# A change to a kernel

A Trainium2 kernel in raw Bass. Each change is traced through the code before it is run; then its result is given, and at the end why.

## The inputs

From the reference program:

~~~python
kernel_name = 'mk_vit_tower_cls_d1_tok_img768_r4_c4f0d3'
~~~

The reference program's inputs, by name, type and shape:

~~~text
x: float32 [64, 3, 224, 224]
cls_tok: float32 [1, 1, 192]
L0_tok_conv_w: float32 [3, 192, 768]
L0_tok_class_emb: float32 [3, 192]
L0_tok_pos_emb: float32 [3, 197, 192]
L0_tok_M_diag: float32 [576]
L0_tok_M_a: float32 [576, 64]
L0_tok_M_b: float32 [64, 192]
L0_tok_ln_w: float32 [192]
L0_tok_ln_b: float32 [192]
L0_attn_A_log: float32 [192, 16]
L0_attn_D_param: float32 [192]
L0_attn_W_bc: float32 [192, 32]
L0_attn_W_dt: float32 [192, 48]
L0_attn_W_dtp: float32 [48, 192]
L0_attn_b_dt: float32 [192]
L0_attn_rms_scale: float32 [192]
L0_ffn_enc_w: float32 [192, 64]
L0_ffn_enc_b: float32 [64]
L0_ffn_sw_w: float32 [64, 8]
L0_ffn_sw_b: float32 [8]
L0_ffn_w1: float32 [8, 192, 64]
L0_ffn_b1: float32 [8, 64]
L0_ffn_w2: float32 [8, 64, 192]
L0_ffn_b2: float32 [8, 192]
~~~

## The kernel

This version passes the check below. Parts that the changes do not touch are left out, as marked.

~~~python
import math
import concourse.bass as bass
from concourse import mybir
from contextlib import ExitStack
FP32 = mybir.dt.float32
BF16 = mybir.dt.bfloat16
ALU = mybir.AluOpType
ACT = mybir.ActivationFunctionType
AXIS = mybir.AxisListType
B, CH, IMG = 64, 3, 224
P, HP = 16, 14
D, N, R, NM = 192, 16, 48, 3
RANK, E, ER = 64, 8, 64
SEQ = HP * HP + 2
HT = SEQ // 2
PAIRS = B // 2
T = 2
DB = 64
K3 = D // DB
W = D + 2 * N
SEG = SEQ + 1
G = N // 2
BW = K3 * SEG
GW = 2 * BW
PH = P // 2
KR = CH * P
KP = 64 + KR
HC = E * ER // 128
MC = 2 * NM
LN_EPS = 1e-5
RMS_EPS = 1e-6
CLAMP_MID = (10.0 + 0.0001) / 2.0
CLAMP_HALF = (10.0 - 0.0001) / 2.0
MASK = float(2.0 ** 60)
ZEROS_LOADS = 5
ZEROS_FIRST = 12
ZEROS_ALL = ZEROS_FIRST + 2
FOLD_MIXED = 3 + MC
FOLD_SPREAD = FOLD_MIXED + 14
FOLD_ALL = FOLD_SPREAD + 7
class Signal:
    def __init__(self, sem, steps):
        self.sem, self.steps = sem, steps
    def at(self, pair, k=None):
        return self.sem, pair * self.steps + (self.steps if k is None else k)
def first(pair):
    return isinstance(pair, int) and pair == 0
def alive(pair):
    return not isinstance(pair, int) or 0 <= pair < PAIRS
def build_program(nc, x, cls_tok, conv_w, class_emb, pos_emb, M_diag, M_a, M_b, ln_w, ln_b, A_log, D_param,
# ... lines 51 to 53 left out
    with ctx:
        def sb(name, shape, dt=FP32):
            return ctx.enter_context(nc.sbuf_tensor(name, shape, dt))
        def pb(name, shape, dt=FP32):
            return ctx.enter_context(nc.psum_tensor(name, shape, dt))
        def signal(name, steps):
            return Signal(ctx.enter_context(nc.semaphore(name)), steps)
        idn = sb("idn", [128, 128])
# ... lines 62 to 67 left out
        w_eff = sb("w_eff", [KP, PH, D])
        tok_bias = sb("tok_bias", [HT, 2, D])
        lnw = sb("lnw", [HT, 2, D])
        lnb = sb("lnb", [HT, 2, D])
        dpar = sb("dpar", [HT, 2, D])
        rms_t = sb("rms_t", [HT, D])
        bdt_t = sb("bdt_t", [HT, 2, D])
        wp = sb("wp", [128, K3, W])
        a_bias = sb("a_bias", [128, K3, N])
        w1_s = sb("w1_s", [128, 2, E * ER])
# ... lines 78 to 80 left out
        b2_s = sb("b2_s", [E, D])
        br_t = sb("br_t", [HT, E])
        x_img = sb("x_img", [KP, T, SEQ * P])
        y_tok = sb("y_tok", [HT, 4 * D])
        bn6 = sb("bn6", [HT, 4, 6])
        mv1 = sb("mv1", [HT, 4, 2])
        mv2 = sb("mv2", [HT, 4, 2])
        mv3 = sb("mv3", [HT, 4, 2])
        six_count = sb("six_count", [HT, 4])
        bn6b = sb("bn6b", [HT, 4, 6])
        bn6c = sb("bn6c", [HT, 4, 6])
        neg_mean = sb("neg_mean", [HT, 4])
        shift = sb("shift", [HT, 4])
        rs1 = sb("rs1", [HT, 2, 4])
        rs2 = sb("rs2", [HT, 2, 4])
        rs3 = sb("rs3", [HT, 2, 4])
        h_tok = sb("h_tok", [HT, 4 * D])
        xn = sb("xn", [HT, 4 * D])
        hres = sb("hres", [HT, 2, 4 * D])
        xnT = sb("xnT", [128, 3, SEG])
        xd = sb("xd", [HT, 4 * D])
        nx = sb("nx", [HT, 4 * D])
        ex = sb("ex", [HT, 4 * D])
        lnu = sb("lnu", [HT, 4 * D])
        rem = sb("rem", [HT, 4 * D])
        sp_t = xd
        ms = sb("ms", [HT, 3, 4])
        dn, lnd = ex, lnu
        bcq = sb("bcq", [HT, 2, 3, T * N])
# ... lines 110 to 124 left out
        h2 = sb("h2", [HT, 4 * D])
        x2 = sb("x2", [HT, 4 * D])
# ... lines 127 to 162 left out
        front_ps = pb("front_ps", [128, 2, 512])
# ... lines 164 to 166 left out
        def tile(t, m):
            return t.rearrange("p (j k t d) -> p j t k d", j=2, k=K3, t=T)[:, m % 2, m // 2]
        def rows_of(t, m):
            return t[:, m * D:(m + 1) * D]
        def by_image(t):
            return t.rearrange("p (a t d) -> p t a d", a=2 * K3, t=T)
        def over_images(t):
            return t.rearrange("p j (k d) -> p (j k) d", k=K3).unsqueeze(1).broadcast_to([HT, T, 2 * K3, DB])
        weights_in = signal("weights_in", 0)
# ... lines 176 to 178 left out
        consts_set = signal("consts_set", 0)
        x_in = [signal(f"x_in{t}", 2 * CH * 16) for t in range(T)]
        out_stored = signal("out_stored", T * 16)
        tokens_pe = signal("tokens_pe", 4)
        tok_stats = signal("tok_stats", 10)
        tok_rstd = signal("tok_rstd", 2)
        h_ready = signal("h_ready", 17)
        h_rstd = signal("h_rstd", 2)
        xn_ready = signal("xn_ready", 4)
        hres_ready = signal("hres_ready", 2)
        xnT_pe = signal("xnT_pe", 2)
        xnT_act = signal("xnT_act", 2)
        proj_pe = signal("proj_pe", 4)
        proj_dve = signal("proj_dve", 11)
        softplus_act = signal("softplus_act", 3)
        softplus_pool = signal("softplus_pool", 1)
        softplus_dve = signal("softplus_dve", 3)
        rms_act = signal("rms_act", 6)
        delta_dve = signal("delta_dve", 4)
# ... lines 198 to 214 left out
        h2_dve = signal("h2_dve", 12)
        h2_rstd = signal("h2_rstd", 2)
        x2_act = signal("x2_act", 8)
# ... lines 218 to 231 left out
        SETUP_LOADS = []
        @block.sync
        def _(sp):
            n = [0]
            def load(dst, src, columns=False):
                sp.dma_start(dst, src, allow_slow_non_contiguous=columns).then_inc(weights_in.sem, 16)
                n[0] += 1
            def load_x(p, t):
                if not first(p):
                    sp.wait_ge(*tokens_pe.at(p - 1, 2 * t + 2))
                for half in range(2):
                    for c in range(CH):
                        row = 64 * half + P * c
                        dst = x_img[row:row + P, t, 2 * P:].rearrange("p (h w) -> p h w", h=HP)
                        sp.dma_start(dst[:, :, 0:IMG - PH * half], x_v[p * T + t, c, :, :, PH * half:]) \
                          .then_inc(x_in[t].sem, 16)
            def store(p):
                sp.wait_ge(*out_dve.at(p))
                for t in range(T):
                    sp.dma_start(out_v[p, t], o_t[:, 2 * t * D:2 * (t + 1) * D].rearrange("p (j d) -> p j d", j=2)) \
                      .then_inc(out_stored.sem, 16)
# ... lines 253 to 278 left out
            for j in range(2):
                load(lnw[j == 0:HT, j, :], ln_w.partition_broadcast(HT - (j == 0)))
                load(lnb[j == 0:HT, j, :], ln_b.partition_broadcast(HT - (j == 0)))
                load(dpar[:, j, :], D_param.partition_broadcast(HT))
                load(bdt_t[:, j, :], b_dt.partition_broadcast(HT))
            load(lnb[0:1, 0, :], cls_tok[0, :, :])
            load(rms_t[:, :], rms_scale.partition_broadcast(HT))
            load(w2_s[:, :, :], w2.rearrange("(c e) r d -> (e r) c d", e=2))
            load(b1_s[:, :], b1.rearrange("(c e) r -> (e r) c", e=2), columns=True)
            load(b2_s[:, :], b2)
# ... lines 289 to 293 left out
            def iteration(q):
                if alive(q - 2):
                    store(q - 2)
                for t in range(T):
                    if alive(q + 3):
                        load_x(q + 3, t)
# ... lines 300 to 307 left out
        def _(pool):
            for view in (pos_s[0:1, 0, :], cls_s, lnw[0:1, 0, :], lnb[0:1, 0, :], x_img[:, :, :], w_eff[:, :, :],
                         xnT[:, :, 0:1], gT[:, :, 0:1], bT[:, :, :], cT[:, :, :], qT[:, :, :],
                         bcq[:, :, :, :]):
                nc.gpsimd.memset(view, 0.0).then_inc(zeros_set.sem, 1)
            pool.wait_ge(fold_dve.sem, FOLD_ALL)
            nc.gpsimd.memset(a_ring[:, :, :].rearrange("p g (k w) -> p (g k) w", w=SEG)[:, :, 0:1], 0.0) \
                .then_inc(zeros_set.sem, 1)
            nc.gpsimd.memset(v_buf[:, :, 0:1], 0.0).then_inc(zeros_set.sem, 1)
            def z_sum(q, g):
                pool.wait_ge(*v_dve.at(q, g + 1))
                if not (first(q) and g < 2):
                    pool.wait_ge(*scan_dve.at(q, g - 1))
                nc.gpsimd.tensor_tensor(z_buf[:, g % 2, :], v_buf[:, g % 2, 1:1 + GW], v_buf[:, g % 2, 0:GW], ALU.add) \
                    .then_inc(z_pool.sem, 1)
            def state_sum(q, g, par):
                pool.wait_ge(*p_dve.at(q, g + 1))
                pr = p_buf[:, g % 2, :]
                for u in range(2):
                    if not (first(q) and g == 0 and u == 0):
                        pool.wait_ge(*y_pool.at(q, 2 * g + u))
                    nc.gpsimd.tensor_tensor(acc[:, par, :], acc[:, par, :], p_buf[:, g % 2, u * BW:(u + 1) * BW],
                                            ALU.add).then_inc(y_pool.sem, 1)
            def softplus_rest(p):
                pool.wait_ge(*softplus_dve.at(p, 1))
                nc.gpsimd.tensor_tensor(rem[:, :], ex[:, :], rem[:, :], ALU.subtract).then_inc(softplus_pool.sem, 1)
            def residual(p, par):
                pool.wait_ge(*xn_ready.at(p))
                if not (isinstance(p, int) and p < 2):
                    pool.wait_ge(*h2_dve.at(p - 2, 2))
                nc.gpsimd.tensor_tensor(by_image(hres[:, par, :]), by_image(xn[:, :]), over_images(dpar[:, :, :]), ALU.mult) \
                    .then_inc(hres_ready.sem, 1)
                pool.wait_ge(*hres_ready.at(p, 1))
                nc.gpsimd.tensor_tensor(hres[:, par, :], hres[:, par, :], h_tok[:, :], ALU.add) \
                    .then_inc(hres_ready.sem, 1)
            def iteration(q, par):
                for g in range(G):
                    if alive(q) and g + 1 < G:
                        z_sum(q, g + 1)
                    if alive(q + 1) and g + 1 == G:
                        z_sum(q + 1, 0)
                    if alive(q):
                        state_sum(q, g, par)
                    if alive(q + 1) and g == 1:
                        softplus_rest(q + 1)
                    if alive(q + 1) and g == 2:
                        residual(q + 1, 1 - par)
            for q in (-1, 0, 1):
                iteration(q, q % 2)
            with pool.Fori(0, (PAIRS - 4) // 2) as i:
                iteration(i * 2 + 2, 0)
                iteration(i * 2 + 3, 1)
            for q in range(PAIRS - 2, PAIRS):
                iteration(q, q % 2)
        @block.scalar
        def _(act):
            act.wait_ge(fold_dve.sem, FOLD_ALL)
            def rstd(p, stats, mv, rs, done):
                act.wait_ge(*stats.at(p))
                nc.scalar.activation(rs[:, 0, :], mv[:, :, 1], ACT.Ln, bias=eps[0:HT, 0:1]).then_inc(done.sem, 1)
                act.wait_ge(*done.at(p, 1))
                nc.scalar.activation(rs[:, 1, :], rs[:, 0, :], ACT.Exp, scale=-0.5).then_inc(done.sem, 1)
            def xnT_copy(p):
                if not first(p):
                    act.wait_ge(*g_dve.at(p - 1))
                act.wait_ge(*xnT_pe.at(p))
                nc.scalar.activation(xnT[:, 0:2, 1:], front_ps[:, 0, 0:2 * SEQ].rearrange("p (k w) -> p k w", k=2),
                                     ACT.Copy).then_inc(xnT_act.sem, 1)
                nc.scalar.activation(xnT[:, 2, 1:], front_ps[:, 1, 0:SEQ], ACT.Copy).then_inc(xnT_act.sem, 1)
            def softplus(p):
                act.wait_ge(*proj_dve.at(p, 2))
                if not first(p):
                    act.wait_ge(*clamp_act.at(p - 1))
                nc.scalar.activation(nx[:, :], xd[:, :], ACT.Abs).then_inc(softplus_act.sem, 1)
                act.wait_ge(*softplus_act.at(p, 1))
                nc.scalar.activation(ex[:, :], nx[:, :], ACT.Exp, scale=-1.0).then_inc(softplus_act.sem, 1)
                act.wait_ge(*softplus_act.at(p, 2))
                nc.scalar.activation(lnu[:, :], ex[:, :], ACT.Ln, bias=1.0).then_inc(softplus_act.sem, 1)
            def rms(p):
                act.wait_ge(*softplus_dve.at(p))
                for m in range(4):
                    nc.scalar.activation(tile(rem[:, :], m), tile(sp_t[:, :], m), ACT.Square, accum_out=ms[:, 0, m:m + 1]) \
                        .then_inc(rms_act.sem, 1)
                act.wait_ge(*rms_act.at(p, 4))
                nc.scalar.activation(ms[:, 1, :], ms[:, 0, :], ACT.Ln, scale=1.0 / D, bias=eps[0:HT, 1:2]) \
                    .then_inc(rms_act.sem, 1)
                act.wait_ge(*rms_act.at(p, 5))
                nc.scalar.activation(ms[:, 2, :], ms[:, 1, :], ACT.Exp, scale=-0.5).then_inc(rms_act.sem, 1)
            def clamp(p):
                act.wait_ge(*delta_dve.at(p))
                nc.scalar.activation(nx[:, :], dn[:, :], ACT.Tanh, scale=1.0 / CLAMP_HALF, bias=eps[0:HT, 2:3]) \
                    .then_inc(clamp_act.sem, 1)
                nc.scalar.preload_act_table_set("natural_log_exp_and_others")
                act.wait_ge(*clamp_act.at(p, 1))
                nc.scalar.activation(lnd[:, :], nx[:, :], ACT.Ln, scale=CLAMP_HALF, bias=eps[0:HT, 3:4]) \
                    .then_inc(clamp_act.sem, 1)
            def lnd_copy(p):
                act.wait_ge(*lnd_pe.at(p))
                if not first(p):
                    act.wait_ge(*a_act.at(p - 1))
                ab = front_ps[:, 0, 0:2 * SEQ].rearrange("p (k w) -> p k w", k=2)
                tail = front_ps[:, 1, 0:SEQ]
                nc.scalar.activation(sqT[:, 0:2, :], ab, ACT.Exp, scale=0.5).then_inc(lnd_act.sem, 1)
                nc.scalar.activation(sqT[:, 2, :], tail, ACT.Exp, scale=0.5).then_inc(lnd_act.sem, 1)
                nc.scalar.activation(ldT[:, 0:2, :], ab, ACT.Copy).then_inc(lnd_act.sem, 1)
                nc.scalar.activation(ldT[:, 2, :], tail, ACT.Copy).then_inc(lnd_act.sem, 1)
            def decays(p, g):
                if g == 0:
                    act.wait_ge(*lnd_act.at(p))
                if not first(p):
                    act.wait_ge(*scan_dve.at(p - 1, g + 1))
                for u in range(2):
                    for k in range(K3):
                        col = (u * K3 + k) * SEG
                        nc.scalar.activation(a_ring[:, g, col + 1:col + SEG], ldT[:, k, :], ACT.Tanh, scale=-0.5,
                                             bias=a_bias[:, k, 2 * g + u:2 * g + u + 1]).then_inc(a_act.sem, 1)
            def x2_normalise(p):
                rstd(p, h2_dve, mv3, rs3, h2_rstd)
                act.wait_ge(*h2_rstd.at(p))
                for m in range(4):
                    nc.scalar.activation(shift[:, m:m + 1], rs3[:, 1, m:m + 1], ACT.Copy, scale=neg_mean[:, m:m + 1]) \
                        .then_inc(x2_act.sem, 1)
                if not first(p):
                    act.wait_ge(*out_stored.at(p - 1))
                for m in range(4):
                    act.wait_ge(*x2_act.at(p, m + 1))
                    nc.scalar.activation(rows_of(x2, m).rearrange("p (k d) -> p k d", k=K3), tile(h2[:, :], m), ACT.Identity,
                                         scale=rs3[:, 1, m:m + 1], bias=shift[:, m:m + 1]).then_inc(x2_act.sem, 1)
            def x2T_copy(p):
                act.wait_ge(*x2T_pe.at(p))
                nc.scalar.activation(x2T[:, 0, :], back_ps[:, 0, 0:T * SEQ], ACT.Copy).then_inc(x2T_act.sem, 1)
                nc.scalar.activation(x2T[0:DB, 1, :], back_ps[0:DB, 1, 0:T * SEQ], ACT.Copy).then_inc(x2T_act.sem, 1)
            def route_exp(p):
                act.wait_ge(*route_dve.at(p))
                nc.scalar.activation(er[:, :, :], lg[:, :, :], ACT.Exp).then_inc(route_act.sem, 1)
            def hidden(p, c):
                act.wait_ge(*hid_pe.at(p, c + 1))
                nc.scalar.activation(hid[:, c, :], back_ps[:, c % 2, 0:T * SEQ], ACT.Gelu, bias=b1_s[:, c:c + 1]) \
                    .then_inc(hid_act.sem, 1)
            def iteration(q):
# ... lines 448 to 458 left out
                if back:
                    x2T_copy(q - 1)
                if tok:
                    rstd(q + 2, tok_stats, mv1, rs1, tok_rstd)
                if front:
                    lnd_copy(q + 1)
                if back:
                    route_exp(q - 1)
                if tok:
                    rstd(q + 2, h_ready, mv2, rs2, h_rstd)
                nc.scalar.preload_act_table_set("gelu_and_others")
                for g in range(G):
                    if front:
# ... lines 472 to 484 left out
        def _(pe):
# ... lines 486 to 524 left out
            nc.tensor.matmul(back_ps[0:DB, 1, E:2 * E], encT[:, 128:D], sw_s, start=True, stop=True)
            nc.tensor.matmul(b_ps[0:HT, 0, 0:E], encb_r, sw_s, start=True, stop=True).then_inc(fold_pe.sem, 1)
            pe.wait_ge(fold_dve.sem, FOLD_ALL)
            def tokens(p, m):
                t, j = m // 2, m % 2
                if j == 0:
                    pe.wait_ge(*x_in[t].at(p))
                if m == 0 and not first(p):
                    pe.wait_ge(*proj_dve.at(p - 1, 4))
                for px in range(PH):
                    pixels = x_img[:, t, j * HT * P:(j + 1) * HT * P].rearrange("p (s x) -> p x s", x=P)
                    last = nc.tensor.matmul(front_ps[0:HT, t, j * D:(j + 1) * D], pixels[:, px, :], w_eff[:, px, :],
                                            start=px == 0, stop=px == PH - 1)
                last.then_inc(tokens_pe.sem, 1)
            def to_channels(src, dst, done):
                for k in range(K3):
                    for j in range(2):
                        col = j * T * D + k * 128
                        last = nc.tensor.transpose(dst[:, k // 2, (k % 2) * SEQ + j * HT:(k % 2) * SEQ + (j + 1) * HT],
                                                   src[:, col:col + 128], idn[0:HT, 0:HT])
                    if k:
                        last.then_inc(done.sem, 1)
            def xn_transpose(p):
                pe.wait_ge(*xn_ready.at(p))
                if not first(p):
                    pe.wait_ge(*lnd_act.at(p - 1))
                to_channels(xn, front_ps, xnT_pe)
            def project(p, m):
                if m == 0:
                    pe.wait_ge(*xnT_act.at(p))
                t, j = m // 2, m % 2
                rows, cols = slice(t * DB, (t + 1) * DB), slice(1 + j * HT, 1 + (j + 1) * HT)
                for k in range(K3):
                    last = nc.tensor.matmul(front_ps[0:HT, t, j * W:(j + 1) * W], xnT[rows, k, cols], wp[rows, k, :],
                                            start=k == 0, stop=k == K3 - 1)
                last.then_inc(proj_pe.sem, 1)
            def bc_transpose(p):
                pe.wait_ge(*proj_dve.at(p))
                if alive(p + 1):
                    pe.wait_ge(*tok_stats.at(p + 1, 1))
                for j in range(2):
                    for k in range(3):
                        last = nc.tensor.transpose(front_bf[0:96, k * 256 + j * 100:k * 256 + j * 100 + HT],
                                                   split[:, j, k, :, :].rearrange("p s n -> p (s n)"), idb[0:HT, 0:HT])
                last.then_inc(bc_pe.sem, 1)
            def lnd_transpose(p):
                pe.wait_ge(*clamp_act.at(p))
                pe.wait_ge(*bc_dve.at(p))
                to_channels(lnd, front_ps, lnd_pe)
            def dot_fill(q, par):
                pe.wait_ge(*bc_dve.at(q))
                nc.tensor.matmul(b_ps[:, 0, 0:SEG], dpick[:, :], qT[:, par, 0:SEG], start=True, stop=True) \
                    .then_inc(dot_pe.sem, 1)
            def group_fill(bank, rows, g, par):
                for u in range(2):
                    last = nc.tensor.matmul(bank[:, u * SEG:(u + 1) * SEG], pick[:, 2 * g + u, :], rows[:, par, 0:SEG],
                                            start=True, stop=True)
                return last
            def b_fill(q, g, par):
                if g == 0:
                    pe.wait_ge(*acc_dve.at(q))
                elif g >= 2:
                    pe.wait_ge(*v_dve.at(q, g - 1))
                group_fill(b_ps[:, g % 2, :], bT, g, par).then_inc(b_pe.sem, 1)
            def c_fill(q, g, par):
                if not (first(q) and g < 2):
                    pe.wait_ge(*p_dve.at(q, g - 1))
                group_fill(c_ps[:, g % 2, :], cT, g, par).then_inc(c_pe.sem, 1)
# ... lines 593 to 601 left out
            def x2_transpose(p):
                pe.wait_ge(*x2_act.at(p))
                for k, rows in enumerate((128, DB)):
                    for m in range(4):
                        last = nc.tensor.transpose(back_ps[0:rows, k, m * HT:(m + 1) * HT],
                                                   x2[:, m * D + 128 * k:m * D + 128 * k + rows], idn[0:HT, 0:HT])
                    last.then_inc(x2T_pe.sem, 1)
            def by_channels(o, columns, weights, last):
                nc.tensor.matmul(o, columns(0, 128), weights(0, 128), start=True, stop=False)
                return nc.tensor.matmul(o, columns(1, DB), weights(1, DB), start=False, stop=last)
            def logits(p):
                pe.wait_ge(*x2T_act.at(p))
                for m in range(4):
                    done = by_channels(back_ps[0:HT, m // 2, (m % 2) * E:(m % 2 + 1) * E],
                                       lambda k, rows: x2T[0:rows, k, m * HT:(m + 1) * HT],
                                       lambda k, rows: wr[0:rows, k, :], True)
                done.then_inc(logit_pe.sem, 1)
            def onehot_transpose(p):
                pe.wait_ge(*route_dve.at(p))
                for m in range(4):
                    last = nc.tensor.transpose(back_ps[0:E, 1, m * HT:(m + 1) * HT], oh[:, m, :], idn[0:HT, 0:HT])
                last.then_inc(onehot_pe.sem, 1)
            def hidden(p, c):
                if c == 0:
                    pe.wait_ge(*onehot_dve.at(p))
                elif c > 1:
                    pe.wait_ge(*hid_act.at(p, c - 1))
                o, cols = back_ps[:, c % 2, 0:T * SEQ], slice(c * 128, (c + 1) * 128)
                by_channels(o, lambda k, rows: w1_s[0:rows, k, cols], lambda k, rows: x2T[0:rows, k, :], False)
                nc.tensor.matmul(o, emask[:, cols], miss[:, :], start=False, stop=True).then_inc(hid_pe.sem, 1)
# ... lines 632 to 643 left out
                def fills(g):
                    if scan and g + 2 < G:
                        b_fill(q, g + 2, par)
                    if scan and g + 1 < G:
                        c_fill(q, g + 1, par)
# ... lines 649 to 702 left out
        def _(dve):
            v = nc.vector
            dve.wait_ge(weights_in.sem, SETUP_LOADS[0])
            dve.wait_ge(zeros_set.sem, ZEROS_FIRST)
            v.memset(eps[:, 0:1], LN_EPS).then_inc(consts_set.sem, 1)
            v.memset(eps[:, 1:2], RMS_EPS).then_inc(consts_set.sem, 1)
            v.memset(eps[:, 2:3], -CLAMP_MID / CLAMP_HALF).then_inc(consts_set.sem, 1)
            v.memset(eps[:, 3:4], CLAMP_MID).then_inc(consts_set.sem, 1)
            v.tensor_copy(idb[:, :], idn[:, :]).then_inc(consts_set.sem, 1)
            v.tensor_tensor(pos_s[:, 0, :], pos_s[:, 0, :], cls_s, ALU.add).then_inc(fold_dve.sem, 1)
            dve.wait_ge(fold_pe.sem, 1)
            v.tensor_copy(maT[:, 0:4, :], front_ps[0:RANK, 0, 0:4 * 96].rearrange("p (k n) -> p k n", k=4)) \
# ... lines 715 to 746 left out
            dve.wait_ge(zeros_set.sem, ZEROS_ALL)
            def by_block(t, m):
                return t[:, m % 2, :].rearrange("p (k d) -> p k d", k=K3)
            def over_tiles(t, width):
                return t.unsqueeze(1).broadcast_to([HT, 4, width])
            def statistics(p, src, six, mv, done, base):
                for m in range(4):
                    v.bn_stats(six[:, m, :], tile(src[:, :], m)).then_inc(done.sem, 1)
                dve.wait_ge(*done.at(p, base + 4))
                v.tensor_copy(six_count[:, :], six[:, :, 0]).then_inc(done.sem, 1)
                for m in range(4):
                    v.bn_aggr(mv[:, m, :], six[:, m, :]).then_inc(done.sem, 1)
            def normalise(dst, src, mv, rs, done):
                for m in range(4):
                    v.tensor_scalar(tile(dst[:, :], m), tile(src[:, :], m), mv[:, m, 0:1], rs[:, 1, m:m + 1],
                                    ALU.subtract, ALU.mult).then_inc(done.sem, 1)
            def tok_1(p):
                dve.wait_ge(*tokens_pe.at(p))
                v.tensor_tensor(by_image(y_tok[:, :]),
                                front_ps[0:HT, :, 0:2 * D].rearrange("p t (a d) -> p t a d", a=2 * K3),
                                over_images(tok_bias[:, :, :]), ALU.add).then_inc(tok_stats.sem, 1)
                dve.wait_ge(*tok_stats.at(p, 1))
                statistics(p, y_tok, bn6, mv1, tok_stats, 1)
            def tok_2(p):
                dve.wait_ge(*tok_rstd.at(p))
                if not first(p):
                    dve.wait_ge(*hres_ready.at(p - 1))
                for m in range(4):
                    v.scalar_tensor_tensor(tile(h_tok[:, :], m), tile(y_tok[:, :], m), mv1[:, m, 0:1], by_block(lnw, m),
                                           ALU.subtract, ALU.mult).then_inc(h_ready.sem, 1)
                for m in range(4):
                    dve.wait_ge(*h_ready.at(p, m + 1))
                    v.scalar_tensor_tensor(tile(h_tok[:, :], m), tile(h_tok[:, :], m), rs1[:, 1, m:m + 1], by_block(lnb, m),
                                           ALU.mult, ALU.add).then_inc(h_ready.sem, 1)
                dve.wait_ge(*h_ready.at(p, 8))
                statistics(p, h_tok, bn6b, mv2, h_ready, 8)
            def tok_3(p):
                dve.wait_ge(*h_rstd.at(p))
                if not first(p):
                    dve.wait_ge(*xnT_pe.at(p - 1))
                    dve.wait_ge(*hres_ready.at(p - 1))
                normalise(xn, h_tok, mv2, rs2, xn_ready)
            def proj_1(p):
                dve.wait_ge(*proj_pe.at(p))
                wide = front_ps[0:HT, :, 0:2 * W].rearrange("p t (j w) -> p t j w", j=2)
                for t in range(T):
                    v.tensor_tensor(xd[:, :].rearrange("p (j k t d) -> p t j k d", j=2, k=K3, t=T)[:, t],
                                    wide[:, t, :, 0:D].rearrange("p j (k d) -> p j k d", k=K3),
                                    bdt_t[:, :, :].rearrange("p j (k d) -> p j k d", k=K3), ALU.add) \
                        .then_inc(proj_dve.sem, 1)
                for k in range(2):
                    v.tensor_copy(bcq[:, :, k, :].rearrange("p j (t n) -> p t j n", t=T),
                                  wide[:, :, :, D + N * k:D + N * (k + 1)]).then_inc(proj_dve.sem, 1)
                dve.wait_ge(*proj_dve.at(p, 4))
                v.tensor_tensor(prod[:, :, :], bcq[:, :, 0, :], bcq[:, :, 1, :], ALU.mult).then_inc(proj_dve.sem, 1)
                dve.wait_ge(*proj_dve.at(p, 5))
                v.tensor_reduce(bcq[:, :, 2, 0:T], prod[:, :, :].rearrange("p j (t n) -> p j t n", t=T),
                                AXIS.X, ALU.add).then_inc(proj_dve.sem, 1)
                src = bcq
                for s, rest in enumerate((res1, res2, None)):
                    dve.wait_ge(*proj_dve.at(p, 6 + 2 * s))
                    v.tensor_copy(split[:, :, :, s, :], src[:, :, :, :]).then_inc(proj_dve.sem, 1)
                    if rest is not None:
                        dve.wait_ge(*proj_dve.at(p, 7 + 2 * s))
                        v.tensor_tensor(rest[:, :, :, :], src[:, :, :, :], split[:, :, :, s, :], ALU.subtract) \
                            .then_inc(proj_dve.sem, 1)
                        src = rest
            def proj_2(p):
                dve.wait_ge(*softplus_act.at(p, 2))
                v.tensor_scalar(rem[:, :], ex[:, :], 1.0, 1.0, ALU.add, ALU.subtract).then_inc(softplus_dve.sem, 1)
                dve.wait_ge(*softplus_act.at(p))
                v.scalar_tensor_tensor(sp_t[:, :], xd[:, :], 0.0, lnu[:, :], ALU.max, ALU.add) \
                    .then_inc(softplus_dve.sem, 1)
                dve.wait_ge(*softplus_dve.at(p, 2))
                dve.wait_ge(*softplus_pool.at(p))
                v.tensor_tensor(sp_t[:, :], sp_t[:, :], rem[:, :], ALU.add).then_inc(softplus_dve.sem, 1)
            def proj_3(p):
                dve.wait_ge(*rms_act.at(p))
                for m in range(4):
                    v.scalar_tensor_tensor(tile(dn[:, :], m), tile(sp_t[:, :], m), ms[:, 2, m:m + 1],
                                           rms_t[:, :].rearrange("p (k d) -> p k d", k=K3),
                                           ALU.mult, ALU.mult).then_inc(delta_dve.sem, 1)
            def bc_copy(p, par):
                dve.wait_ge(*bc_pe.at(p))
                for k, dst in enumerate((bT, cT, qT)):
                    v.tensor_copy(dst[:, par, 1:SEG].rearrange("p (j w) -> p j w", j=2),
                                  front_bf[0:96, k * 256:k * 256 + 200].rearrange("p (j w) -> p j w", j=2)[:, :, 0:HT]) \
                        .then_inc(bc_dve.sem, 1)
            def g_make(p):
                dve.wait_ge(*lnd_act.at(p, 2))
                v.tensor_tensor(gT[:, :, 1:], xnT[:, :, 1:], xnT[:, :, 0:SEQ], ALU.add).then_inc(g_dve.sem, 1)
                dve.wait_ge(*g_dve.at(p, 1))
                v.scalar_tensor_tensor(gT[:, :, 1:], sqT[:, :, :], 0.25, gT[:, :, 1:], ALU.mult, ALU.mult) \
                    .then_inc(g_dve.sem, 1)
            def dot_term(q, par):
                dve.wait_ge(*dot_pe.at(q))
                dve.wait_ge(*g_dve.at(q))
                v.tensor_tensor(acc[:, par, :].rearrange("p (k w) -> p k w", k=K3), gT[:, :, :],
                                b_ps[:, 0, 0:SEG].unsqueeze(1).broadcast_to([128, K3, SEG]), ALU.mult) \
                    .then_inc(acc_dve.sem, 1)
# ... lines 847 to 869 left out
            def back_1(p, par):
                dve.wait_ge(*hres_ready.at(p))
                for j in range(2):
                    dve.wait_ge(*yT_pe.at(p, j + 1))
                    cols = slice(j * T * D, (j + 1) * T * D)
                    v.tensor_tensor(h2[:, cols], hres[:, par, cols], back_ps[0:HT, j, 0:T * D], ALU.add) \
                        .then_inc(h2_dve.sem, 1)
                dve.wait_ge(*h2_dve.at(p, 2))
                statistics(p, h2, bn6c, mv3, h2_dve, 2)
                dve.wait_ge(*h2_dve.at(p, 11))
                v.tensor_scalar(neg_mean[:, :], mv3[:, :, 0], -1.0, None, ALU.mult).then_inc(h2_dve.sem, 1)
            def back_3(p):
                s = route_dve
                dve.wait_ge(*logit_pe.at(p))
                v.tensor_tensor(lg[:, :, :].rearrange("p (t j) e -> p t j e", t=T),
                                back_ps[0:HT, :, 0:2 * E].rearrange("p t (j e) -> p t j e", j=2),
                                br_t[:, :].unsqueeze(1).unsqueeze(1).broadcast_to([HT, T, 2, E]), ALU.add).then_inc(s.sem, 1)
                dve.wait_ge(*s.at(p, 1))
                v.tensor_reduce(lmax[:, 0, :], lg[:, :, :], AXIS.X, ALU.max).then_inc(s.sem, 1)
                dve.wait_ge(*s.at(p, 2))
                v.tensor_tensor(lg[:, :, :], lg[:, :, :], lmax[:, 0, :].unsqueeze(2).broadcast_to([HT, 4, E]),
                                ALU.subtract).then_inc(s.sem, 1)
                dve.wait_ge(*s.at(p, 3))
                v.tensor_scalar(rank[:, :, :], lg[:, :, :], 0.0, None, ALU.is_equal).then_inc(s.sem, 1)
                dve.wait_ge(*s.at(p, 4))
                v.tensor_tensor(rank[:, :, :], rank[:, :, :], over_tiles(desc[:, :], E), ALU.mult).then_inc(s.sem, 1)
                dve.wait_ge(*s.at(p, 5))
                v.tensor_reduce(lmax[:, 1, :], rank[:, :, :], AXIS.X, ALU.max).then_inc(s.sem, 1)
                dve.wait_ge(*s.at(p, 6))
                v.tensor_tensor(oh[:, :, :], rank[:, :, :], lmax[:, 1, :].unsqueeze(2).broadcast_to([HT, 4, E]),
                                ALU.is_equal).then_inc(s.sem, 1)
            def back_4(p):
                dve.wait_ge(*onehot_pe.at(p))
                v.tensor_copy(ohT[:, :], back_ps[0:E, 1, 0:T * SEQ]).then_inc(onehot_dve.sem, 1)
                v.tensor_scalar(miss[:, :], back_ps[0:E, 1, 0:T * SEQ], -1.0, None, ALU.add).then_inc(onehot_dve.sem, 1)
# ... lines 905 to 917 left out
            def iteration(q, par):
                scan, front, tok, back, last = (alive(q + o) for o in (0, 1, 2, -1, -2))
                def step(g):
                    if scan and g + 1 < G:
                        v_make(q, g + 1)
                    if front and g + 1 == G:
                        v_make(q + 1, 0)
                    if scan:
                        scan_group(q, g)
# ... lines 927 to 949 left out
                if back:
                    back_4(q - 1)
                step(5)
                if tok:
                    tok_3(q + 2)
                step(6)
                if front:
                    g_make(q + 1)
# ... lines 958 to 966 left out
_INS = ["x", "cls_tok", "L0_tok_conv_w", "L0_tok_class_emb", "L0_tok_pos_emb", "L0_tok_M_diag", "L0_tok_M_a",
# ... lines 968 to 970 left out
def shape_constants():
# ... lines 972 to 982 left out
    desc = np.tile(np.arange(E, 0, -1, dtype=np.float32), (HT, 1))
    return {"ident": ident, "eye_split": eye_split, "state_pick": pick.reshape(3 * T * N, N, 128),
            "dot_pick": dot.reshape(3 * T * N, 128), "expert_mask": mask, "rank_desc": desc}
def kernel(**inputs):
# ... lines 987 to 992 left out
    for name, value in [(n, inputs[n]) for n in _INS] + list(shape_constants().items()):
        a = _np.ascontiguousarray(value)
        arrays[f"in_{name}_dram"] = a
        args.append(nc.dram_tensor(f"in_{name}_dram", a.shape, _mybir.dt.from_np(a.dtype), kind="ExternalInput").ap())
    args.append(nc.dram_tensor("out_0_dram", (B, SEQ, D), FP32, kind="ExternalOutput").ap())
# ... lines 998 to 1001 left out
~~~

## The check

Each version is built for the chip and then run in the instruction-level simulator with its race detector on. The run must end, and the outputs must be finite and agree with the reference within bounds. A version can fail by a data race, a semaphore race, a deadlock, NaN or inf, wrong values, a read of memory that it has not written, or a refusal by the build. The simulator fills memory that was never written with NaN and refuses most reads of bytes that still belong to an earlier tile.

## Change 1, to the kernel above

~~~diff
--- before.py
+++ after.py
@@ -71,7 +71,8 @@
         lnb = sb("lnb", [HT, 2, D])
         dpar = sb("dpar", [HT, 2, D])
         rms_t = sb("rms_t", [HT, D])
-        bdt_t = sb("bdt_t", [HT, 2, D])
+        bdt_t = sb("bdt_t", [1, D])
+        ones = sb("ones", [1, HT])
         wp = sb("wp", [128, K3, W])
         a_bias = sb("a_bias", [128, K3, N])
         w1_s = sb("w1_s", [128, 2, E * ER])
@@ -81,7 +82,6 @@
         b2_s = sb("b2_s", [E, D])
         br_t = sb("br_t", [HT, E])
         x_img = sb("x_img", [KP, T, SEQ * P])
-        y_tok = sb("y_tok", [HT, 4 * D])
         bn6 = sb("bn6", [HT, 4, 6])
         mv1 = sb("mv1", [HT, 4, 2])
         mv2 = sb("mv2", [HT, 4, 2])
@@ -89,8 +89,10 @@
         six_count = sb("six_count", [HT, 4])
         bn6b = sb("bn6b", [HT, 4, 6])
         bn6c = sb("bn6c", [HT, 4, 6])
-        neg_mean = sb("neg_mean", [HT, 4])
-        shift = sb("shift", [HT, 4])
+        neg_mean2 = sb("neg_mean2", [HT, 4])
+        neg_mean3 = sb("neg_mean3", [HT, 4])
+        shift2 = sb("shift2", [HT, 4])
+        shift3 = sb("shift3", [HT, 4])
         rs1 = sb("rs1", [HT, 2, 4])
         rs2 = sb("rs2", [HT, 2, 4])
         rs3 = sb("rs3", [HT, 2, 4])
@@ -180,17 +182,18 @@
         x_in = [signal(f"x_in{t}", 2 * CH * 16) for t in range(T)]
         out_stored = signal("out_stored", T * 16)
         tokens_pe = signal("tokens_pe", 4)
-        tok_stats = signal("tok_stats", 10)
+        tok_stats = signal("tok_stats", 13)
         tok_rstd = signal("tok_rstd", 2)
-        h_ready = signal("h_ready", 17)
+        h_ready = signal("h_ready", 14)
         h_rstd = signal("h_rstd", 2)
-        xn_ready = signal("xn_ready", 4)
+        xn_ready = signal("xn_ready", 8)
         hres_ready = signal("hres_ready", 2)
         xnT_pe = signal("xnT_pe", 2)
         xnT_act = signal("xnT_act", 2)
         proj_pe = signal("proj_pe", 4)
-        proj_dve = signal("proj_dve", 11)
-        softplus_act = signal("softplus_act", 3)
+        bc_act = signal("bc_act", 2)
+        proj_dve = signal("proj_dve", 7)
+        softplus_act = signal("softplus_act", 10)
         softplus_pool = signal("softplus_pool", 1)
         softplus_dve = signal("softplus_dve", 3)
         rms_act = signal("rms_act", 6)
@@ -280,8 +283,8 @@
                 load(lnw[j == 0:HT, j, :], ln_w.partition_broadcast(HT - (j == 0)))
                 load(lnb[j == 0:HT, j, :], ln_b.partition_broadcast(HT - (j == 0)))
                 load(dpar[:, j, :], D_param.partition_broadcast(HT))
-                load(bdt_t[:, j, :], b_dt.partition_broadcast(HT))
             load(lnb[0:1, 0, :], cls_tok[0, :, :])
+            load(bdt_t[:, :], b_dt.rearrange("(o d) -> o d", o=1))
             load(rms_t[:, :], rms_scale.partition_broadcast(HT))
             load(w2_s[:, :, :], w2.rearrange("(c e) r d -> (e r) c d", e=2))
             load(b1_s[:, :], b1.rearrange("(c e) r -> (e r) c", e=2), columns=True)
@@ -362,8 +365,8 @@
         @block.scalar
         def _(act):
             act.wait_ge(fold_dve.sem, FOLD_ALL)
-            def rstd(p, stats, mv, rs, done):
-                act.wait_ge(*stats.at(p))
+            def rstd(p, stats, mv, rs, done, k=None):
+                act.wait_ge(*stats.at(p, k))
                 nc.scalar.activation(rs[:, 0, :], mv[:, :, 1], ACT.Ln, bias=eps[0:HT, 0:1]).then_inc(done.sem, 1)
                 act.wait_ge(*done.at(p, 1))
                 nc.scalar.activation(rs[:, 1, :], rs[:, 0, :], ACT.Exp, scale=-0.5).then_inc(done.sem, 1)
@@ -375,13 +378,22 @@
                                      ACT.Copy).then_inc(xnT_act.sem, 1)
                 nc.scalar.activation(xnT[:, 2, 1:], front_ps[:, 1, 0:SEQ], ACT.Copy).then_inc(xnT_act.sem, 1)
             def softplus(p):
-                act.wait_ge(*proj_dve.at(p, 2))
+                act.wait_ge(*proj_pe.at(p))
                 if not first(p):
                     act.wait_ge(*clamp_act.at(p - 1))
-                nc.scalar.activation(nx[:, :], xd[:, :], ACT.Abs).then_inc(softplus_act.sem, 1)
-                act.wait_ge(*softplus_act.at(p, 1))
+                    act.wait_ge(*delta_dve.at(p - 1))
+                    act.wait_ge(*proj_dve.at(p - 1))
+                for k in range(2):
+                    nc.scalar.activation(bcq[:, :, k, :].rearrange("p j (t n) -> p t j n", t=T),
+                                         front_ps[0:HT, :, 0:2 * W].rearrange("p t (j w) -> p t j w", j=2)
+                                         [:, :, :, D + N * k:D + N * (k + 1)], ACT.Copy).then_inc(bc_act.sem, 1)
+                for dst, func in ((nx, ACT.Abs), (xd, ACT.Relu)):
+                    for m in range(4):
+                        nc.scalar.activation(tile(dst[:, :], m), front_ps[0:HT, m // 2, (m % 2) * W:(m % 2) * W + D]
+                                             .rearrange("p (k d) -> p k d", k=K3), func).then_inc(softplus_act.sem, 1)
+                act.wait_ge(*softplus_act.at(p, 4))
                 nc.scalar.activation(ex[:, :], nx[:, :], ACT.Exp, scale=-1.0).then_inc(softplus_act.sem, 1)
-                act.wait_ge(*softplus_act.at(p, 2))
+                act.wait_ge(*softplus_act.at(p, 9))
                 nc.scalar.activation(lnu[:, :], ex[:, :], ACT.Ln, bias=1.0).then_inc(softplus_act.sem, 1)
             def rms(p):
                 act.wait_ge(*softplus_dve.at(p))
@@ -421,18 +433,27 @@
                         col = (u * K3 + k) * SEG
                         nc.scalar.activation(a_ring[:, g, col + 1:col + SEG], ldT[:, k, :], ACT.Tanh, scale=-0.5,
                                              bias=a_bias[:, k, 2 * g + u:2 * g + u + 1]).then_inc(a_act.sem, 1)
+            def normalise(p, dst, src, rs, neg_mean, shift, done, free):
+                for m in range(4):
+                    nc.scalar.activation(shift[:, m:m + 1], rs[:, 1, m:m + 1], ACT.Copy, scale=neg_mean[:, m:m + 1]) \
+                        .then_inc(done.sem, 1)
+                if not first(p):
+                    for used in free:
+                        act.wait_ge(*used.at(p - 1))
+                for m in range(4):
+                    act.wait_ge(*done.at(p, m + 1))
+                    nc.scalar.activation(dst[m], tile(src[:, :], m), ACT.Identity, scale=rs[:, 1, m:m + 1],
+                                         bias=shift[:, m:m + 1]).then_inc(done.sem, 1)
+            def xn_normalise(p):
+                rstd(p, h_ready, mv2, rs2, h_rstd)
+                act.wait_ge(*h_rstd.at(p))
+                normalise(p, [tile(xn[:, :], m) for m in range(4)], h_tok, rs2, neg_mean2, shift2, xn_ready,
+                          (xnT_pe, hres_ready))
             def x2_normalise(p):
                 rstd(p, h2_dve, mv3, rs3, h2_rstd)
                 act.wait_ge(*h2_rstd.at(p))
-                for m in range(4):
-                    nc.scalar.activation(shift[:, m:m + 1], rs3[:, 1, m:m + 1], ACT.Copy, scale=neg_mean[:, m:m + 1]) \
-                        .then_inc(x2_act.sem, 1)
-                if not first(p):
-                    act.wait_ge(*out_stored.at(p - 1))
-                for m in range(4):
-                    act.wait_ge(*x2_act.at(p, m + 1))
-                    nc.scalar.activation(rows_of(x2, m).rearrange("p (k d) -> p k d", k=K3), tile(h2[:, :], m), ACT.Identity,
-                                         scale=rs3[:, 1, m:m + 1], bias=shift[:, m:m + 1]).then_inc(x2_act.sem, 1)
+                normalise(p, [rows_of(x2, m).rearrange("p (k d) -> p k d", k=K3) for m in range(4)], h2, rs3, neg_mean3,
+                          shift3, x2_act, (out_stored,))
             def x2T_copy(p):
                 act.wait_ge(*x2T_pe.at(p))
                 nc.scalar.activation(x2T[:, 0, :], back_ps[:, 0, 0:T * SEQ], ACT.Copy).then_inc(x2T_act.sem, 1)
@@ -459,13 +480,13 @@
                 if back:
                     x2T_copy(q - 1)
                 if tok:
-                    rstd(q + 2, tok_stats, mv1, rs1, tok_rstd)
+                    rstd(q + 2, tok_stats, mv1, rs1, tok_rstd, 9)
                 if front:
                     lnd_copy(q + 1)
                 if back:
                     route_exp(q - 1)
                 if tok:
-                    rstd(q + 2, h_ready, mv2, rs2, h_rstd)
+                    xn_normalise(q + 2)
                 nc.scalar.preload_act_table_set("gelu_and_others")
                 for g in range(G):
                     if front:
@@ -530,12 +551,13 @@
                 if j == 0:
                     pe.wait_ge(*x_in[t].at(p))
                 if m == 0 and not first(p):
-                    pe.wait_ge(*proj_dve.at(p - 1, 4))
+                    pe.wait_ge(*softplus_act.at(p - 1, 8))
                 for px in range(PH):
                     pixels = x_img[:, t, j * HT * P:(j + 1) * HT * P].rearrange("p (s x) -> p x s", x=P)
-                    last = nc.tensor.matmul(front_ps[0:HT, t, j * D:(j + 1) * D], pixels[:, px, :], w_eff[:, px, :],
-                                            start=px == 0, stop=px == PH - 1)
-                last.then_inc(tokens_pe.sem, 1)
+                    nc.tensor.matmul(front_ps[0:HT, t, j * D:(j + 1) * D], pixels[:, px, :], w_eff[:, px, :],
+                                            start=px == 0, stop=False)
+                nc.tensor.matmul(front_ps[0:HT, t, j * D:(j + 1) * D], idn[0:HT, 0:HT], tok_bias[:, j, :],
+                                 start=False, stop=True).then_inc(tokens_pe.sem, 1)
             def to_channels(src, dst, done):
                 for k in range(K3):
                     for j in range(2):
@@ -555,13 +577,14 @@
                 t, j = m // 2, m % 2
                 rows, cols = slice(t * DB, (t + 1) * DB), slice(1 + j * HT, 1 + (j + 1) * HT)
                 for k in range(K3):
-                    last = nc.tensor.matmul(front_ps[0:HT, t, j * W:(j + 1) * W], xnT[rows, k, cols], wp[rows, k, :],
-                                            start=k == 0, stop=k == K3 - 1)
-                last.then_inc(proj_pe.sem, 1)
+                    nc.tensor.matmul(front_ps[0:HT, t, j * W:(j + 1) * W], xnT[rows, k, cols], wp[rows, k, :],
+                                            start=k == 0, stop=False)
+                nc.tensor.matmul(front_ps[0:HT, t, j * W:j * W + D], ones[:, :], bdt_t[:, :], start=False, stop=True) \
+                    .then_inc(proj_pe.sem, 1)
             def bc_transpose(p):
                 pe.wait_ge(*proj_dve.at(p))
                 if alive(p + 1):
-                    pe.wait_ge(*tok_stats.at(p + 1, 1))
+                    pe.wait_ge(*tok_stats.at(p + 1))
                 for j in range(2):
                     for k in range(3):
                         last = nc.tensor.transpose(front_bf[0:96, k * 256 + j * 100:k * 256 + j * 100 + HT],
@@ -708,6 +731,7 @@
             v.memset(eps[:, 1:2], RMS_EPS).then_inc(consts_set.sem, 1)
             v.memset(eps[:, 2:3], -CLAMP_MID / CLAMP_HALF).then_inc(consts_set.sem, 1)
             v.memset(eps[:, 3:4], CLAMP_MID).then_inc(consts_set.sem, 1)
+            v.memset(ones[:, :], 1.0).then_inc(consts_set.sem, 1)
             v.tensor_copy(idb[:, :], idn[:, :]).then_inc(consts_set.sem, 1)
             v.tensor_tensor(pos_s[:, 0, :], pos_s[:, 0, :], cls_s, ALU.add).then_inc(fold_dve.sem, 1)
             dve.wait_ge(fold_pe.sem, 1)
@@ -749,73 +773,55 @@
                 return t[:, m % 2, :].rearrange("p (k d) -> p k d", k=K3)
             def over_tiles(t, width):
                 return t.unsqueeze(1).broadcast_to([HT, 4, width])
+            def tiles(t):
+                return [tile(t[:, :], m) for m in range(4)]
             def statistics(p, src, six, mv, done, base):
                 for m in range(4):
-                    v.bn_stats(six[:, m, :], tile(src[:, :], m)).then_inc(done.sem, 1)
+                    v.bn_stats(six[:, m, :], src[m]).then_inc(done.sem, 1)
                 dve.wait_ge(*done.at(p, base + 4))
                 v.tensor_copy(six_count[:, :], six[:, :, 0]).then_inc(done.sem, 1)
                 for m in range(4):
                     v.bn_aggr(mv[:, m, :], six[:, m, :]).then_inc(done.sem, 1)
-            def normalise(dst, src, mv, rs, done):
-                for m in range(4):
-                    v.tensor_scalar(tile(dst[:, :], m), tile(src[:, :], m), mv[:, m, 0:1], rs[:, 1, m:m + 1],
-                                    ALU.subtract, ALU.mult).then_inc(done.sem, 1)
             def tok_1(p):
                 dve.wait_ge(*tokens_pe.at(p))
-                v.tensor_tensor(by_image(y_tok[:, :]),
-                                front_ps[0:HT, :, 0:2 * D].rearrange("p t (a d) -> p t a d", a=2 * K3),
-                                over_images(tok_bias[:, :, :]), ALU.add).then_inc(tok_stats.sem, 1)
-                dve.wait_ge(*tok_stats.at(p, 1))
-                statistics(p, y_tok, bn6, mv1, tok_stats, 1)
-            def tok_2(p):
-                dve.wait_ge(*tok_rstd.at(p))
+                made = [front_ps[0:HT, m // 2, (m % 2) * D:(m % 2 + 1) * D] for m in range(4)]
+                statistics(p, made, bn6, mv1, tok_stats, 0)
+                dve.wait_ge(*tok_stats.at(p, 9))
                 if not first(p):
                     dve.wait_ge(*hres_ready.at(p - 1))
                 for m in range(4):
-                    v.scalar_tensor_tensor(tile(h_tok[:, :], m), tile(y_tok[:, :], m), mv1[:, m, 0:1], by_block(lnw, m),
-                                           ALU.subtract, ALU.mult).then_inc(h_ready.sem, 1)
+                    v.scalar_tensor_tensor(tile(h_tok[:, :], m), made[m].rearrange("p (k d) -> p k d", k=K3), mv1[:, m, 0:1],
+                                           by_block(lnw, m), ALU.subtract, ALU.mult).then_inc(tok_stats.sem, 1)
+            def tok_2(p):
+                dve.wait_ge(*tok_rstd.at(p))
+                dve.wait_ge(*tok_stats.at(p))
                 for m in range(4):
-                    dve.wait_ge(*h_ready.at(p, m + 1))
                     v.scalar_tensor_tensor(tile(h_tok[:, :], m), tile(h_tok[:, :], m), rs1[:, 1, m:m + 1], by_block(lnb, m),
                                            ALU.mult, ALU.add).then_inc(h_ready.sem, 1)
-                dve.wait_ge(*h_ready.at(p, 8))
-                statistics(p, h_tok, bn6b, mv2, h_ready, 8)
-            def tok_3(p):
-                dve.wait_ge(*h_rstd.at(p))
-                if not first(p):
-                    dve.wait_ge(*xnT_pe.at(p - 1))
-                    dve.wait_ge(*hres_ready.at(p - 1))
-                normalise(xn, h_tok, mv2, rs2, xn_ready)
+                dve.wait_ge(*h_ready.at(p, 4))
+                statistics(p, tiles(h_tok), bn6b, mv2, h_ready, 4)
+                dve.wait_ge(*h_ready.at(p, 13))
+                v.tensor_scalar(neg_mean2[:, :], mv2[:, :, 0], -1.0, None, ALU.mult).then_inc(h_ready.sem, 1)
             def proj_1(p):
-                dve.wait_ge(*proj_pe.at(p))
-                wide = front_ps[0:HT, :, 0:2 * W].rearrange("p t (j w) -> p t j w", j=2)
-                for t in range(T):
-                    v.tensor_tensor(xd[:, :].rearrange("p (j k t d) -> p t j k d", j=2, k=K3, t=T)[:, t],
-                                    wide[:, t, :, 0:D].rearrange("p j (k d) -> p j k d", k=K3),
-                                    bdt_t[:, :, :].rearrange("p j (k d) -> p j k d", k=K3), ALU.add) \
-                        .then_inc(proj_dve.sem, 1)
-                for k in range(2):
-                    v.tensor_copy(bcq[:, :, k, :].rearrange("p j (t n) -> p t j n", t=T),
-                                  wide[:, :, :, D + N * k:D + N * (k + 1)]).then_inc(proj_dve.sem, 1)
-                dve.wait_ge(*proj_dve.at(p, 4))
+                dve.wait_ge(*bc_act.at(p))
                 v.tensor_tensor(prod[:, :, :], bcq[:, :, 0, :], bcq[:, :, 1, :], ALU.mult).then_inc(proj_dve.sem, 1)
-                dve.wait_ge(*proj_dve.at(p, 5))
+                dve.wait_ge(*proj_dve.at(p, 1))
                 v.tensor_reduce(bcq[:, :, 2, 0:T], prod[:, :, :].rearrange("p j (t n) -> p j t n", t=T),
                                 AXIS.X, ALU.add).then_inc(proj_dve.sem, 1)
                 src = bcq
                 for s, rest in enumerate((res1, res2, None)):
-                    dve.wait_ge(*proj_dve.at(p, 6 + 2 * s))
+                    dve.wait_ge(*proj_dve.at(p, 2 + 2 * s))
                     v.tensor_copy(split[:, :, :, s, :], src[:, :, :, :]).then_inc(proj_dve.sem, 1)
                     if rest is not None:
-                        dve.wait_ge(*proj_dve.at(p, 7 + 2 * s))
+                        dve.wait_ge(*proj_dve.at(p, 3 + 2 * s))
                         v.tensor_tensor(rest[:, :, :, :], src[:, :, :, :], split[:, :, :, s, :], ALU.subtract) \
                             .then_inc(proj_dve.sem, 1)
                         src = rest
             def proj_2(p):
-                dve.wait_ge(*softplus_act.at(p, 2))
+                dve.wait_ge(*softplus_act.at(p, 9))
                 v.tensor_scalar(rem[:, :], ex[:, :], 1.0, 1.0, ALU.add, ALU.subtract).then_inc(softplus_dve.sem, 1)
                 dve.wait_ge(*softplus_act.at(p))
-                v.scalar_tensor_tensor(sp_t[:, :], xd[:, :], 0.0, lnu[:, :], ALU.max, ALU.add) \
+                v.tensor_tensor(sp_t[:, :], xd[:, :], lnu[:, :], ALU.add) \
                     .then_inc(softplus_dve.sem, 1)
                 dve.wait_ge(*softplus_dve.at(p, 2))
                 dve.wait_ge(*softplus_pool.at(p))
@@ -875,9 +881,9 @@
                     v.tensor_tensor(h2[:, cols], hres[:, par, cols], back_ps[0:HT, j, 0:T * D], ALU.add) \
                         .then_inc(h2_dve.sem, 1)
                 dve.wait_ge(*h2_dve.at(p, 2))
-                statistics(p, h2, bn6c, mv3, h2_dve, 2)
+                statistics(p, tiles(h2), bn6c, mv3, h2_dve, 2)
                 dve.wait_ge(*h2_dve.at(p, 11))
-                v.tensor_scalar(neg_mean[:, :], mv3[:, :, 0], -1.0, None, ALU.mult).then_inc(h2_dve.sem, 1)
+                v.tensor_scalar(neg_mean3[:, :], mv3[:, :, 0], -1.0, None, ALU.mult).then_inc(h2_dve.sem, 1)
             def back_3(p):
                 s = route_dve
                 dve.wait_ge(*logit_pe.at(p))
@@ -950,8 +956,6 @@
                 if back:
                     back_4(q - 1)
                 step(5)
-                if tok:
-                    tok_3(q + 2)
                 step(6)
                 if front:
                     g_make(q + 1)
~~~

### Trace

1. The hunks, in order.
 - `bdt_t` shrinks to [1, D], `ones` [1, HT] is new, and `y_tok` goes.
 - `neg_mean` and `shift` each split in two.
 - Steps: `tok_stats` 13, `h_ready` 14, `xn_ready` 8, `bc_act` 2, `proj_dve` 7, `softplus_act` 10.
 - One `bdt_t` load replaces two.
 - `rstd` takes k. ACT now makes B/C in `bcq`, nx by Abs and xd by Relu, straight from `front_ps`.
 - ACT `normalise` serves both xn and x2. The ACT iteration calls `xn_normalise`.
 - PE `tokens` adds an identity matmul of `tok_bias`, and `project` adds a K=1 bias matmul. The waits of `tokens` and `bc_transpose` change.
 - DVE sets `ones`. `tok_1` reads PSUM directly and writes `h_tok`, `tok_2` is shorter, and `tok_3` goes. `proj_1` and `proj_2` are trimmed.

2. Counts per pair.
 - `tok_stats`: 4 bn_stats + 1 copy + 4 bn_aggr + 4 products = 13. Inside `statistics`, base 0 waits for 4. The mean is read after 9.
 - `h_ready`: 4 + 4 + 1 + 4 + 1 = 14. Base 4 waits for 8, and `neg_mean2` waits for 13.
 - `xn_ready`: 4 shifts + 4 tiles = 8. `at(p, m + 1)` covers each shift.
 - `proj_dve`: product 1, reduce 2, then copies at 3, 5, 7 and remainders at 4, 6. The waits 2, 4, 6 and 3, 5 match.
 - `softplus_act`: Abs 1..4, Relu 5..8, Exp 9, Ln 10. The waits 4 and 9 match.
 For p=1 all bases shift by the declared steps, so they agree.

3. Setup values. `load` counts itself through `n[0] += 1`, so one load fewer lowers the total with it. DVE waits `SETUP_LOADS[0]` before folding, and PE waits `fold_dve` at `FOLD_ALL` before `project` reads `bdt_t`. `ones` is memset before the fold instructions on the same DVE queue, which the Trainium skill's PSUM page calls strict FIFO. FIFO alone is not proof of landing, but many fold instructions with waits follow, and `eps` reaches ACT behind the same `FOLD_ALL`. `consts_set` now reaches 6. Any wait on it lies in left-out lines. `tok_bias` is made inside the fold, whose lines are also left out; its reader moves from DVE to PE, behind `FOLD_ALL`.

4. The token bias matmul: `idn[0:HT, 0:HT]` is [99, 99] and `tok_bias[:, j, :]` is [99, 192]. The output is [99, 192] in bank t, columns j*192, ending at 384, inside 512. px=0 starts the group, px=1..7 add, and the bias adds last. The j=1 start clears bits over the bank (PSUM rules), but the j=0 group is already complete and its data stays. Fp32 identity times bias gives tok_bias.

5. The projection bias: [1, 99] by [1, 192] into columns j*224 to j*224+191. Columns 192..223 hold B and C and get no bias, as before. They end on a `stop=False` matmul. Does this leave them unreadable? The Trainium skill's PSUM page says `last_mm` has no observable effect on hardware, and the ACT reader waits all four `proj_pe`. The values are complete.

6. Row tiles in `project`. For t=0 the channel matmuls use rows 0..63 and bank 0. For t=1 they use rows 64..127 and bank 1, and the added `ones` matmul starts at partition 0 and also writes bank 1. The Trainium skill's PSUM page warns that two row tiles of one tiling mode writing one bank and quadrant at once collide. Here K=64 takes a 64-row tile and K=1 the smallest one, so the modes differ. The measured collision is stated for one mode; for mixed modes the skill gives no result. MATMULs start and complete in program order, but by that page overlap in the bank is not ruled out. This remains a risk rather than a shown failure.

7. PSUM lifetimes. Project output of p is read by two Copies (`bc_act`), four Abs and four Relu. `tokens(p+1)` waits `softplus_act.at(p, 8)`, the last Relu. The Copies come earlier on ACT, a strict FIFO, and DVE no longer reads these columns. Token output is now read until the thirteenth `tok_stats`. `bc_transpose(p)`, the next overwriter, waits `tok_stats.at(p + 1)`, which is 13. For pair 0, `xn_transpose(0)` waits `xn_ready`, which follows all 13. No reader is overtaken.

8. SBUF reuse by ACT.
 - `bcq` is read by DVE up to `proj_dve` 7; ACT waits `proj_dve.at(p - 1)` in full.
 - `xd` aliases `sp_t`, read by `proj_3`; ACT waits `delta_dve.at(p - 1)`. The Square readers are on ACT itself, and `rms` waits `rms_act.at(p, 4)` after them.
 - `nx` is read by the clamp's Ln, and `clamp_act.at(p - 1)` covers it.
 - `lnu` aliases `lnd`, read by PE; ACT's earlier `lnd_copy(p - 1)` waited `lnd_pe`.
 - The zero fill of `bcq` precedes FOLD_ALL through DVE's `ZEROS_FIRST` wait.

9. `h_tok` and `xn`. The products in `tok_1(p)` overwrite `h_tok` after `hres_ready.at(p - 1)`. That follows `xn_ready.at(p - 1)`=8, hence ACT's reads, and Pool's own reads. `tok_2` waits `tok_stats.at(p)` before its in-place update. ACT writes `xn` after `xnT_pe` and `hres_ready` of p-1. `mv2` and `neg_mean2` are rewritten only after `tok_rstd` of the next pair, later on ACT than their reads. `rs1` for p+1 follows `tok_stats.at(p+1, 9)`, later on DVE than `tok_2(p)`.

10. Operands. `bn_stats` and `scalar_tensor_tensor` read one PSUM tensor each, their other tensor being in SBUF. `made[m]` as (k d) gives [99, 3, 64], the shape of `tile(h_tok)`. Two PSUM tensor inputs never meet. ACT writes only fp32 SBUF. The Copy of B and C has p t j n on both sides. xn = h*rs - mean*rs equals the old (h - mean)*rs. Relu(x) + Ln(1 + Exp(-|x|)) equals the old max form.

11. Could the moved wait close a cycle? `tok_1(q+2)` now waits `hres_ready.at(q+1)`, and `bc_transpose(q+1)` waits for all of `tok_1`. Pool issues `residual(q+1)` at g == 2, after `z_sum(q, 3)` and `state_sum(q, 2)`. These need `v_dve` 4 and `p_dve` 3, from DVE `step(2)`, and also `h2_dve.at(q - 1, 2)`. `c_fill(q, 2)` comes from PE `fills(1)`. So DVE must place `step(2)` and `back_1` before `tok_1`, and PE `fills(1)` before `bc_transpose`. Formerly `tok_2` and `tok_3`, not `tok_1`, needed this. The deciding iteration lines are left out. ACT's printed order, with the token rstd after `x2T_copy`, fits a `tok_1` placed after `back_1`, but does not prove it.

12. Removed waits. `tok_3` carried waits on `xnT_pe` and `hres_ready`; both return in `free`. `xn_normalise(q+2)` sits on ACT after `lnd_copy`, and its `xnT_pe.at(q+1)` comes from a transpose that ACT's own `xnT_copy(q+1)` already passed. Its `hres_ready.at(q+1)` is implied by `h_ready(q+2)`. No new cycle arises there.

13. Weighing. Every printed count, lifetime and shape closes. The two open risks are the earlier `hres_ready` wait, a certain deadlock if `tok_1` precedes `step(2)`, and the mixed row tiles of step 6. The riskiest new access is the long PSUM read in `tok_1`, closed by `pe.wait_ge(*tok_stats.at(p + 1))`. The forecast is a pass, with deadlock as the likeliest failure.

Verdict before the run: it passes the check (chance of passing: 66 in 100).

### Result

The version passed the check.

## Why change 1 passed

A near version failed with a data race:

~~~text
PsumBankConflict: PSUM bank conflict (core 0): Activation READ(front_ps) and the earlier DVE READ(front_ps) both use PSUM bank 4, partitions 0-31, and nothing orders them: the earlier instruction is DVE instruction #65 and engine Activation is only synchronized with DVE instructions through #63.
Prior Instruction I-3588 : DVE TensorCopy out=[dt.float32@bcq_set+32:[[192, 99], [16, 2], [96, 2], [1, 16]]] in=[dt.float32@front_ps_set+208:[[1024, 99], [512, 2], [224, 2], [1, 16]]]  update:S[proj_dve]++1
[cut]
~~~

From that version to this one (the hunks that bear on the fault; 2 others are left out):

~~~diff
--- before.py
+++ after.py
@@ -382,4 +383,9 @@
                     act.wait_ge(*clamp_act.at(p - 1))
                     act.wait_ge(*delta_dve.at(p - 1))
+                    act.wait_ge(*proj_dve.at(p - 1))
+                for k in range(2):
+                    nc.scalar.activation(bcq[:, :, k, :].rearrange("p j (t n) -> p t j n", t=T),
+                                         front_ps[0:HT, :, 0:2 * W].rearrange("p t (j w) -> p t j w", j=2)
+                                         [:, :, :, D + N * k:D + N * (k + 1)], ACT.Copy).then_inc(bc_act.sem, 1)
                 for dst, func in ((nx, ACT.Abs), (xd, ACT.Relu)):
                     for m in range(4):
@@ -799,20 +804,15 @@
                 v.tensor_scalar(neg_mean2[:, :], mv2[:, :, 0], -1.0, None, ALU.mult).then_inc(h_ready.sem, 1)
             def proj_1(p):
-                dve.wait_ge(*proj_pe.at(p))
-                wide = front_ps[0:HT, :, 0:2 * W].rearrange("p t (j w) -> p t j w", j=2)
-                for k in range(2):
-                    v.tensor_copy(bcq[:, :, k, :].rearrange("p j (t n) -> p t j n", t=T),
-                                  wide[:, :, :, D + N * k:D + N * (k + 1)]).then_inc(proj_dve.sem, 1)
-                dve.wait_ge(*proj_dve.at(p, 2))
+                dve.wait_ge(*bc_act.at(p))
                 v.tensor_tensor(prod[:, :, :], bcq[:, :, 0, :], bcq[:, :, 1, :], ALU.mult).then_inc(proj_dve.sem, 1)
-                dve.wait_ge(*proj_dve.at(p, 3))
+                dve.wait_ge(*proj_dve.at(p, 1))
                 v.tensor_reduce(bcq[:, :, 2, 0:T], prod[:, :, :].rearrange("p j (t n) -> p j t n", t=T),
                                 AXIS.X, ALU.add).then_inc(proj_dve.sem, 1)
                 src = bcq
                 for s, rest in enumerate((res1, res2, None)):
-                    dve.wait_ge(*proj_dve.at(p, 4 + 2 * s))
+                    dve.wait_ge(*proj_dve.at(p, 2 + 2 * s))
                     v.tensor_copy(split[:, :, :, s, :], src[:, :, :, :]).then_inc(proj_dve.sem, 1)
                     if rest is not None:
-                        dve.wait_ge(*proj_dve.at(p, 5 + 2 * s))
+                        dve.wait_ge(*proj_dve.at(p, 3 + 2 * s))
                         v.tensor_tensor(rest[:, :, :, :], src[:, :, :, :], split[:, :, :, s, :], ALU.subtract) \
                             .then_inc(proj_dve.sem, 1)
~~~

The easiest place to break is `softplus`. ACT now reads the projection in `front_ps` for Abs and Relu, and a second engine reading those banks would collide even though neither writes.

In the near version, `proj_1` still ran `v.tensor_copy(bcq[:, :, k, :]...` from `wide` on DVE. Both engines could start after `proj_pe`, with nothing between them. The message names the DVE TensorCopy, with input `front_ps_set+208` = D + N and output `bcq_set+32`, so it is the k=1 copy. The ACT reader is not named; it is likely an Abs or Relu of `softplus`.

This version issues those copies as `ACT.Copy` on the same in-order ACT queue, and `proj_1` on DVE starts from `dve.wait_ge(*bc_act.at(p))`, reading `bcq` and what is made from it, and no PSUM. For every pair but the last, the next DVE read of these banks, `tok_1(p+1)`, waits `tokens_pe`, behind `softplus_act.at(p - 1, 8)` in `tokens`. The original kernel was safe because DVE alone read the projection and Abs read `xd`.

The rule comes from the message. The Trainium skill's PSUM page agrees: ScalarE-read with VectorE-read on one bank and quadrant raises a collision.

The trace in hindsight. The forecast was right. Step 7 decided it: "DVE no longer reads these columns", though it argued lifetimes and never named two readers in one bank as the hazard. One figure is loose: step 8 says that DVE reads `bcq` up to `proj_dve` 7, but the last read of `bcq` is the remainder at 4, and 5 to 7 read `res1` and `res2`; the full wait covers both. Step 7's "No reader is overtaken" lacks the last pair: there `alive(p + 1)` fails, and `bc_transpose` waits only `proj_dve`, which follows the Copies but not Abs or Relu; the order must come from left-out lines. Step 3 rested on left-out waits, step 6 on a guessed tile for K=1, step 11 on the unseen iteration. The pass settles step 11's deadlock doubt and, in the simulator, the last pair. It settles nothing about step 6's row tiles on the chip (not run).

To carry over. When one engine's reads of a PSUM result move to another engine, list every remaining reader of that bank and quadrant: ScalarE and VectorE reads need an order even against each other. Recheck the waits of the next PE writer for the last pair as well.
